# A change to a kernel

A Trainium2 kernel in raw Bass. Each change is traced through the code before it is run; then its result is given, and at the end why.

## The inputs

From the reference program:

~~~python
kernel_name = 'mk_gnn_ffn_d1_gnn_r32_4f9da9'
~~~

The reference program's inputs, by name, type and shape:

~~~text
x: float32 [3125, 256]
src: int32 [53125]
dst: int32 [53125]
L0_gnn_W_self: float32 [256, 256]
L0_gnn_W_neigh: float32 [256, 256]
L0_gnn_b: float32 [256]
L0_ffn_gate_w: float32 [256, 16]
L0_ffn_gate_b: float32 [16]
L0_ffn_w1: float32 [16, 256, 512]
L0_ffn_b1: float32 [16, 512]
L0_ffn_w2: float32 [16, 512, 256]
L0_ffn_b2: float32 [16, 256]
L0_ffn_gamma: float32 [256]
L0_ffn_beta: float32 [256]
~~~

## The kernel

This version passes the check below. Parts that the changes do not touch are left out, as marked.

~~~python
import concourse.bass as bass
from concourse import mybir
from contextlib import ExitStack
N = 3125
D = 256
E = 53125
NEXP = 16
F = 512
EPS = 1e-5
P = 128
KC = D // P
FC = F // P
BT = 125
NB = N // BT
# ... lines 15 to 19 left out
BG = BT // GD
QT = 4
NQ = NSEG * P // QT
NBATCH = -(-NGRP // QT)
BQ = -(-BG // QT)
ORING = 3
FBT = 17
FB_ROUNDS = EW // FBT
FAR = 8192.0
LOW = 1562
UNMATCHED = NSEG * P * P - E
DIV = 4195.0
DIV_BITS = 19
HS = 2 * D + 2
AGGW = N + P
WSS = 16.0
WS1 = 16.0
WS2 = 64.0
NITEM = NEXP + (2 * N - NEXP) // P
SKIP = 1 << 20
ARENA = 8176
# ... lines 41 to 46 stand in the diff
STATS_BEFORE = {2: 2, 9: 3, 15: 4}
WINDOWS_BEFORE = 8
TURN_WINDOWS_BEFORE = 12
TAIL = [2, 4, 6, 6, 4, 3]
TAIL_AT = [sum(TAIL[:q]) for q in range(len(TAIL) + 1)]
NT = len(TAIL)
# ... lines 53 to 58 stand in the diff
    ACT = mybir.ActivationFunctionType
    AX = mybir.AxisListType
    ctx = ExitStack()
    with ctx:
        def sb(name, shape, dt=f32):
            return ctx.enter_context(nc.sbuf_tensor(name, shape, dt))
        def sem(name):
            return ctx.enter_context(nc.semaphore(name))
# ... lines 67 to 70 left out
        z_tab = dram("z_tab", [2 * N, D])
        W1 = sb("W1", [P, NEXP, 2, KC, F], f16)
        W2 = sb("W2", [P, NEXP, 2, FC, D], f16)
# ... lines 74 to 79 stand in the diff
        ident16 = sb("ident16", [P, P], f16)
        iotap = sb("iotap", [P, 1])
        mhalf = sb("mhalf", [P, 8])
        quads = sb("quads", [P, 3])
        quads_eps = sb("quads_eps", [P, 3])
        iota16 = sb("iota16", [P, P], f16)
        ones16 = sb("ones16", [P, P], f16)
        lower16 = sb("lower16", [BT, BT], f16)
        gw = sb("gw", [P, KC, NEXP])
        gb_b = sb("gb_b", [BT, NEXP])
        beta_b = sb("beta_b", [BT, D])
        b1T = sb("b1T", [P, NEXP * FC])
        lg = sb("lg", [BT, NEXP])
        m8 = sb("m8", [BT, 8])
        i8 = sb("i8", [BT, 8], u32)
        val = sb("val", [BT, NB, 2])
        ohs = [sb(f"ohs{v}", [BT, NEXP], f16) for v in range(2)]
        cum = sb("cum", [BT, NEXP], f16)
        tok2 = sb("tok2", [BT, 2])
        ratio = sb("ratio", [BT, NB])
        epsr = sb("epsr", [BT, NB])
        items = sb("items", [1, NITEM + 4], i32)
        tok_of = sb("tok_of", [P, NITEM + 4], i32)
        meta_of = sb("meta_of", [P, NITEM + 4], i32)
        rstds = sb("rstds", [BT, NB])
        irregular = sb("irregular", [1, 1], i32)
        arena = sb("arena", [P, ARENA])
        at = [0]
        def part(words):
            a = at[0]
            at[0] += words
            assert at[0] <= ARENA, at[0]
            return arena[:, a:a + words]
        w1_f = W1[:, :, :, :, :].rearrange("p e s c f -> p (e s c f)").bitcast(f32)
        w2_f = W2[:, :, :, :, :].rearrange("p e s c f -> p (e s c f)").bitcast(f32)
        agg_f = AGG[:, :, :].rearrange("p k c -> p (k c)")
        LASTW = (NEXP - 1) * KC * F
        X = w2_f[0:BT, 0:NB * D].rearrange("p (b d) -> p b d", d=D)
# ... lines 118 to 151 left out
        wsn = scratch(2 * KC * 2 * D // 2).bitcast(f16).rearrange("p (a k d) -> p a k d", a=2, k=KC)
        brow_f = scratch(2 * D)[0:33, :]
        brow = scratch(D)[0:33, :].bitcast(f16)
        bias_one = scratch(64)[0:33, :].bitcast(f16)[:, 0:BT]
        b1rows = scratch(P)[0:NEXP * FC, :]
        hT = [scratch(2 * KC * P // 2).bitcast(f16).rearrange("p (a k t) -> p a k t", a=2, k=KC) for _ in range(4)]
        stats0 = scratch(NB * 6)[0:BT, :].rearrange("p (b s) -> p b s", s=6)
        mv0 = scratch(NB * 2)[0:BT, :].rearrange("p (b s) -> p b s", s=2)
        rstd0, nmr0, *tmp0 = [scratch(NB)[0:BT, :] for _ in range(4)]
        iota_f = scratch(P)
        lower_f = scratch(BT)[0:BT, :]
        fb_node = scratch(FBT)[0:BT, :].bitcast(i32)
        fb_acc = scratch(D + 1)[0:BT, :]
        fb_deg = scratch(2)[0:BT, :]
        fb_f = w2_f[0:BT, NB * D:NB * D + FBT * (D + P // 2)]
        fb_msg = [fb_f[:, u * D:(u + 1) * D].bitcast(f16) for u in range(FBT)]
        fb_sel = [fb_f[:, FBT * D + u * P // 2:FBT * D + (u + 1) * P // 2].bitcast(f16) for u in range(FBT)]
        assert FBT * (D + P // 2) <= NB * D
# ... lines 170 to 172 left out
        row_tok = agg_f[0:BT, AGGW:AGGW + NB * D].bitcast(f16).rearrange("p (b v k c) -> p b v k c", v=2, k=2, c=P)[:, :, 0, :, :]
        row_blk = agg_f[0:BT, AGGW:AGGW + NB * D].bitcast(f16).rearrange("p (b v k c) -> p b v k c", v=2, k=2, c=P)[:, :, 1, :, :]
        HW = part(NB * HS // 2).bitcast(f16).rearrange("p (b w) -> p b w", w=HS)
        edges = part(NQ * QT).bitcast(f16).rearrange("p (q h u) -> p q h u", h=2, u=QT)
        xx = part(2 * D).rearrange("p (a d) -> p a d", d=D)
# ... lines 178 to 186 stand in the diff
        rowi2 = part(2)[0:BT, :].bitcast(i32)
        block1 = part(NB)[0:BT, :]
# ... lines 189 to 206 stand in the diff
        at_e = part(BK * NEXP)[0:BT, :].rearrange("p (b k e) -> p b k e", k=2, e=NEXP)
        eq = part(BK * NITEM // 2)[0:BT, :].bitcast(f16).rearrange("p (j i) -> p j i", i=NITEM)
        itemf = part(BK)[0:BT, :]
        tile_of = part(BK)[0:BT, :].bitcast(i32)
        cnt, ntile, pincl, tile0, upto, scr = [part(NEXP) for _ in range(6)]
        cnti = part(NEXP).bitcast(i32)
# ... lines 213 to 218 left out
        xT = part(2 * 2 * KC * P // 2).bitcast(f16).rearrange("p (s a k t) -> p s a k t", s=2, a=2, k=KC)
# ... lines 220 to 222 left out
        hl = part(2 * F // 2).bitcast(f16).rearrange("p (s t) -> p s t", t=F)
        yo = part(4 * D).rearrange("p (s d) -> p s d", d=D)
        WPLACE = 2 * KC * F + 4 * FC * D
        agg_w = agg_f[:, AFTER_GT:AFTER_GT + WPLACE].bitcast(f16)
        w1e = agg_w[:, 0:4 * KC * F].rearrange("p (s a k f) -> p s a k f", s=2, a=2, k=KC)
        w2e = agg_w[:, 4 * KC * F:2 * WPLACE].rearrange("p (s a c d) -> p s a c d", s=4, a=2, c=FC)
        at[0] = 0
        part(4 * D + 4 * P + 2 * FC + 2 * F + 2 * F + 4 * D)
        wstg3 = arena[:, at[0]:at[0] + KC * F]
        wstg4 = agg_f[:, 0:KC * F]
# ... lines 233 to 264 left out
        PS = ctx.enter_context(nc.psum_tensor("PS", [P, 8, 512], f32))
# ... lines 266 to 270 left out
        p_hw = [PS[0:BT, 2 + v, :] for v in range(4)]
# ... lines 272 to 309 left out
        x_loaded = [sem(f"x_loaded{c}") for c in range(NPRO)]
        x_stats = sem("x_stats")
        rsqrt_steps = sem("rsqrt_steps")
# ... lines 313 to 317 left out
        hw_summed = sem("hw_summed")
# ... lines 319 to 324 left out
        fb_gathered = [sem(f"fb_gathered{u}") for u in range(FBT)]
# ... lines 326 to 333 left out
        loop_open = sem("loop_open")
        oh_ready = sem("oh_ready")
# ... lines 336 to 348 stand in the diff
        xt_lo = sem("xt_lo")
        xx_stored = sem("xx_stored")
        xh_stored = sem("xh_stored")
        xtT_made = sem("xtT_made")
# ... lines 353 to 374 left out
        cols_made = sem("cols_made")
        delta = sem("delta")
# ... lines 377 to 382 stand in the diff
        items_ready = sem("items_ready")
        xs_in = [sem(f"xs_in{s}") for s in range(4)]
# ... lines 385 to 412 left out
        DMA = 16
        def carry(engine):
            engine.sem_inc(waits_passed, 1)
        def counted_link(engine, signal, base):
            n = [0]
            def link(ins, alone=False):
                n[0] += 1
                ins.then_inc(signal, 1)
                engine.wait_ge(signal, base + n[0])
                if alone:
                    carry(engine)
            return link, n
        def rsqrt(v, link, var, tmp, y, eps=None):
# ... lines 426 to 430 left out
            link(v.tensor_scalar(y.bitcast(i32), tmp[1].bitcast(i32), -1.0, float(0x5F3759DF), ALU.mult, ALU.add))
            for c in range(3):
                link(v.scalar_tensor_tensor(tmp[1], y, -0.5, y, ALU.mult, ALU.mult))
                link(v.tensor_tensor(tmp[1], tmp[1], tmp[0], ALU.mult))
                link(v.scalar_tensor_tensor(y, tmp[1], 1.5, y, ALU.add, ALU.mult))
        def rsqrt_column(v, link, var, vs, t, y):
            link(v.scalar_tensor_tensor(vs, quads[0:BT, :], var, quads_eps[0:BT, :], ALU.mult, ALU.add))
            link(v.tensor_scalar(t.bitcast(i32), vs[:, 0:1].bitcast(i32), 1, None, ALU.logical_shift_right))
            link(v.tensor_scalar(y.bitcast(i32), t.bitcast(i32), -1.0, float(0x5F3759DF) - 2.0 ** 31, ALU.mult, ALU.add))
            for c in range(3):
                link(v.scalar_tensor_tensor(t, y, vs[:, c:c + 1], y, ALU.mult, ALU.mult))
                link(v.scalar_tensor_tensor(y, t, 3.0, y, ALU.subtract, ALU.mult))
        def run_item(job, n, ahead, m):
            k = n + ahead
            if m is not None:
# ... lines 446 to 448 left out
        def is_last(j):
            return isinstance(j, int) and j == NB - 1
        def is_late(j):
            return isinstance(j, int) and j >= NB - 2
        def in_end(j):
            return isinstance(j, int) and j >= NB - 3
        def xx_of(j):
            return xx2 if is_last(j) else xx
# ... lines 457 to 464 stand in the diff
                bs = slice(PRO_AT[c], PRO_AT[c + 1])
                for ps in HALVES:
                    sp.dma_start(X[ps, bs, :], x_b[ps, bs, :]).then_inc(x_loaded[c], DMA)
            for t, e in ((gw[:, :, :], gate_w.rearrange("(k p) e -> p k e", p=P)),
                         (gb_b[:, :], gate_b.rearrange("(a d) -> a d", a=1).to_broadcast([BT, NEXP])),
                         (beta_b[:, :], beta.rearrange("(a d) -> a d", a=1).to_broadcast([BT, D])),
                         (b1rows, b1.rearrange("e (c f) -> (e c) f", f=P))):
                sp.dma_start(t, e).then_inc(const_loaded, DMA)
            sp.sem_inc(xx_stored, DMA)
            sp.sem_inc(xh_stored, DMA)
            def xx_store(j):
                sp.wait_ge(x1_ready, j + 1)
                sp.dma_start(out[j * BT:(j + 1) * BT, :], xx_of(j)[0:BT, 0, :]).then_inc(xx_stored, DMA)
            def xh_store(j):
# ... lines 479 to 498 stand in the diff
            xx_store(NB - 1)
            xh_store(NB - 1)
            def xb_load(q):
                bs = slice(TAIL_AT[q], TAIL_AT[q + 1])
                for ps in HALVES:
                    sp.dma_start(xb(bs.start, bs.stop)[ps], out_b[ps, bs, :]).then_inc(xb_loaded[q], DMA)
            sp.wait_ge(last_lo, 2)
            sp.wait_ge(x16_made, 4)
            xb_load(0)
            xb_load(1)
            sp.wait_ge(b2_zeroed, 1)
            for g0 in (0, 32, 64):
                sp.dma_start(b2f[g0:g0 + NEXP, :], b2).then_inc(tail_loaded, DMA)
                sp.dma_start(b2f[g0 + NEXP:g0 + GK, :], beta.rearrange("(a d) -> a d", a=1)).then_inc(tail_loaded, DMA)
            sp.dma_start(gamma_b, gamma.rearrange("(a d) -> a d", a=1).to_broadcast([BT, D])).then_inc(tail_loaded, DMA)
            sp.wait_ge(gates_made, 1)
            xb_load(2)
            xb_load(3)
            sp.wait_ge(w2_copied, NITEM)
            for q in range(4, NT):
                xb_load(q)
            for s in range(4):
                sp.wait_ge(yo_out[s], NITEM // 4 * DMA)
            for q in range(NT):
                bs = slice(TAIL_AT[q], TAIL_AT[q + 1])
                for ps in HALVES:
                    sp.dma_start(Z[ps, bs, :, :], z_b[ps, bs, :, :]).then_inc(z_loaded[q], DMA)
            bs = slice(TAIL_AT[NT - 1], NB)
            sp.wait_ge(out_ready, 1)
            for ps in HALVES:
                sp.dma_start(out_b[ps, bs, :], Y[ps, bs, :]).then_inc(last_stored, DMA)
            sp.wait_ge(last_stored, 2 * DMA)
            sp.wait_ge(out_stored, (NT - 1) * 2 * DMA)
        @block.gpsimd
        def _(pool):
# ... lines 534 to 543 left out
            g.memset(bias_one, 1.0).then_inc(consts_made, 1)
            g.memset(mhalf[:, :], -0.5).then_inc(consts_made, 1)
            g.iota(block1[:, :], [[1, NB]], base=1, channel_multiplier=0, **loose).then_inc(consts_made, 1)
            g.iota(tok2[:, :], [[1, 2]], base=1, channel_multiplier=2, **loose).then_inc(consts_made, 1)
# ... lines 548 to 553 left out
            g.tensor_copy(iota16[:, :], iota_f).then_inc(consts_made, 1)
# ... lines 555 to 557 left out
            def node_scales(c):
                bs = slice(PRO_AT[c], PRO_AT[c + 1])
                y, t0, t1 = rstd0[:, bs], tmp0[0][:, bs], tmp0[1][:, bs]
                link, _ = counted_link(pool, rsqrt_steps, 7 * c)
                pool.wait_ge(x_moments, c + 1)
                link(g.tensor_scalar(t0, mv0[:, bs, 1], EPS, None, ALU.add))
                link(g.tensor_tensor(y, t0, mhalf[0:BT, 0:PRO[c]], ALU.pow))
                link(g.tensor_tensor(t1, y, y, ALU.mult))
                link(g.tensor_tensor(t1, t1, t0, ALU.mult))
                link(g.tensor_scalar(t1, t1, -0.5, 1.5, ALU.mult, ALU.add))
                link(g.tensor_tensor(y, y, t1, ALU.mult))
                link(g.tensor_tensor(t1, mv0[:, bs, 0], y, ALU.mult))
                g.tensor_scalar(nmr0[:, bs], t1, -1.0, None, ALU.mult).then_inc(x_stats, 1)
            node_scales(0)
            pool.wait_ge(starts_made, 1)
            for s in range(NSEG):
# ... lines 574 to 580 stand in the diff
            g.memset(HW[:, :, 2 * D:HS], 1.0).then_inc(cleared, 1)
            pool.wait_ge(flag_ready, 1)
            flag = pool.value_load(irregular[0:1, 0:1], min_val=0, max_val=1)
            with pool.If(flag == 1):
# ... lines 585 to 589 left out
                with pool.Fori(0, NB) as w:
                    with pool.Fori(0, FB_ROUNDS) as r:
                        pool.wait_ge(fb_staged, FB_ROUNDS * w + r + 1)
                        carry(pool)
                        for u in range(FBT):
# ... lines 595 to 600 left out
                g.indirect_dma_start(xsr[:, n % 4, :].bitcast(f16), None, xh_tab[:, :],
                                     bass.IndirectOffsetOnAxis(ap=tok_of[:, n:n + 1], axis=0)).then_inc(xs_in[n % 4], DMA)
            def send(n):
# ... lines 604 to 611 stand in the diff
                g.tensor_tensor(xh[0:BT, 1, :], xt, xh[0:BT, 0, :], ALU.subtract).then_inc(xt_lo, 1)
            pool.wait_ge(tok_of_made, 1)
            pool.wait_ge(xx_stored, (NB + 1) * DMA)
# ... lines 615 to 624 left out
            def row_scales(q):
                s, n = q % 2, TAIL[q]
                y, t0, t1 = rstd3[s][:, 0:n], tmp3[0][:, 0:n], tmp3[1][:, 0:n]
                link, _ = counted_link(pool, scale_steps, 5 * q)
# ... lines 629 to 632 left out
                link(g.tensor_tensor(y, t0, mhalf[0:BT, 0:n], ALU.pow))
# ... lines 634 to 637 left out
            def add_out(q):
                bs = slice(TAIL_AT[q], TAIL_AT[q + 1])
                pool.wait_ge(normed, q + 1)
                pool.wait_ge(xb_loaded[q], 2 * DMA)
                for ps in HALVES:
                    g.dma_start(out_b[ps, bs, :], Y[ps, bs, :], accum_op=ALU.add).then_inc(out_stored, DMA)
# ... lines 644 to 649 left out
        def _(act):
# ... lines 651 to 662 left out
            a.activation(wsn[:, 0, :, :], wsnf, ACT.Copy, scale=WSS).then_inc(wsn_hi, 1)
            for k in range(NB + 3):
                b = k
                if b < NB:
                    if b in PRO_AT:
                        act.wait_ge(x_stats, PRO_AT.index(b) + 1)
                    a.activation(H[:, b, :], X[:, b, :], ACT.Identity, bias=nmr0[:, b:b + 1], scale=rstd0[:, b:b + 1]).then_inc(h_made, 1)
                b = k - 1
                if 0 <= b < NB:
                    act.wait_ge(h_turned, b + 1)
                    if b >= 4:
                        act.wait_ge(hw_summed, b - 3)
                    a.activation(hT[b % 4][:, 0, :, 0:BT], p_hT[b % 2], ACT.Copy).then_inc(hT_hi, 1)
                if b == TURN_WINDOWS_BEFORE + 1:
                    act.wait_ge(edges_turned, 1)
                    for h in range(2):
                        a.activation(edges[:, :, h, :], p_edges[h].rearrange("p (q u) -> p q u", u=QT), ACT.Copy).then_inc(edges_out, 1)
                    a.activation(b1T[:, :], p_b1, ACT.Copy).then_inc(b1_out, 1)
                b = k - 3
                if 0 <= b < NB:
                    act.wait_ge(hw_summed, b + 1)
                    a.activation(HW[0:BT, b, 0:D], p_hw[b % 4][:, D:2 * D], ACT.Copy).then_inc(hw_hi, 1)
            def A_evict(j, s):
# ... lines 686 to 688 left out
                act.wait_ge(tiles_done, BG * j + QT * s + n)
                if j >= 2 and s == 0:
# ... lines 691 to 696 stand in the diff
                a.activation(xh[0:BT, 0, :], xx_of(j)[0:BT, 1, :], ACT.Copy).then_inc(xt_hi, 1)
            def xtT_out(j):
                act.wait_ge(xtT_made, j + 2)
                to, of = (xtT2, p_xT2) if is_last(j) else (xtT, p_xT)
                a.activation(to, of[:, :, 0:BT], ACT.Copy).then_inc(xtT_copied, 1)
# ... lines 702 to 729 stand in the diff
                act.wait_ge(last_loaded, 2 * DMA)
                a.activation(w[:, NEXP - 1, 0, :, :].rearrange("p k f -> p (k f)"), src_f, ACT.Copy, scale=scale).then_inc(last_hi, 1)
            act.wait_ge(delta, 1)
            a.activation(ratio[:, :], ratio[:, :], ACT.Exp).then_inc(ratio_made, 1)
            def x_out(s, m):
# ... lines 735 to 737 left out
                a.activation(xT[:, s % 2, :, :, :], p_x16[s % 2], ACT.Copy).then_inc(x16_copied, 1)
            def relu(s, m):
# ... lines 740 to 743 left out
                for c in range(FC):
                    ins = a.activation(hr[:, s % 2, c * P:(c + 1) * P], p_h[s % 2][:, c * P:(c + 1) * P], ACT.Relu,
                                       bias=b1e[:, s % 2, c:c + 1], scale=1.0 / WS1)
                ins.then_inc(relu_done, 1)
            def high(s, m):
# ... lines 749 to 751 left out
                a.activation(hh[:, s % 2, :], hr[:, s % 2, :], ACT.Copy).then_inc(hi_split, 1)
            def weigh(s, m):
# ... lines 754 to 757 left out
                a.activation(yo[:, s, :], p_y[s % 2], ACT.Copy).then_inc(yo_ready, 1)
# ... lines 759 to 766 left out
            for n in range(-3, NITEM):
                act_step(n)
                if n == 9:
                    act.wait_ge(gates_made, 1)
                    for c in (0, 64):
                        a.activation(G3[:, :, c:c + GK], gates, ACT.Copy).then_inc(g3_hi, 1)
            for lo in range(0, NB, 8):
                hi = min(lo + 8, NB)
                act.wait_ge(gT_made, lo // 8 + 1)
                a.activation(gT[:, lo:hi, 0:BT], p_gT[:, lo:hi, 0:BT], ACT.Copy).then_inc(gT_copied, 1)
# ... lines 777 to 781 left out
            for q in range(NT - 1):
                act.wait_ge(scales_made, q + 1)
                act.wait_ge(centred, q + 1)
                for b in range(TAIL_AT[q], TAIL_AT[q + 1]):
                    c = b - TAIL_AT[q]
                    ins = a.activation(Y[0:BT, b, :], Z[0:BT, b, 0, :], ACT.Copy, scale=rstd3[q % 2][:, c:c + 1])
                ins.then_inc(normed, 1)
        @block.tensor
        def _(pe):
# ... lines 791 to 797 left out
            def turn_h(b):
# ... lines 799 to 801 left out
                for k in range(KC):
                    ins = t.transpose(p_hT[b % 2][:, k, :], H[:, b, k * P:(k + 1) * P], ident[0:BT, 0:BT])
                ins.then_inc(h_turned, 1)
            def project(b):
                pe.wait_ge(hT_lo, b + 1)
# ... lines 807 to 817 stand in the diff
                    for s in range(NSEG):
                        t.transpose(p_edges[h][:, s * P:(s + 1) * P], lokey[:, h, s, :], ident16[:, :])
# ... lines 820 to 832 left out
            pe.sem_inc(xtT_made, 1)
# ... lines 834 to 836 left out
            with pe.If(flag == 1):
                with pe.Fori(0, NB) as w:
                    with pe.Fori(0, FB_ROUNDS) as r:
                        pe.wait_ge(fb_sel_made, FB_ROUNDS * w + r + 1)
                        for u in range(FBT):
# ... lines 842 to 869 left out
            def place(j):
# ... lines 871 to 874 left out
            def turn_xt(j):
                pe.wait_ge(xt_made, j + 1)
# ... lines 877 to 879 left out
                ins.then_inc(xtT_made, 1)
            def gate(j):
# ... lines 882 to 885 left out
                else:
                    pe.wait_ge(logits_out, j + 1)
                    pe.wait_ge(cum_made, j + 1)
                    for k in range(KC):
                        ins = t.matmul(p_lg, xtT[:, k, :], gw[:, k, :], start=(k == 0), stop=(k == KC - 1))
# ... lines 891 to 896 left out
            for i in range(NB):
                for s in range(BQ):
# ... lines 899 to 901 left out
                    if s == 2 and i >= 2:
                        place(i - 2)
# ... lines 904 to 907 left out
            place(NB - 2)
            turn_xt(NB - 1)
            gate(NB - 1)
            place(NB - 1)
            t.matmul(p_cnt, ones16[0:BT, :], cum[:, :], start=True, stop=False)
# ... lines 913 to 919 stand in the diff
                    b, k = divmod(j, 2)
                    t.matmul(p_tok, row_tok[:, b, k, :], eq[:, j, :], start=(j == 0), stop=(j == BK - 1))
                    ins = t.matmul(p_blk, row_blk[:, b, k, :], eq[:, j, :], start=(j == 0), stop=(j == BK - 1))
                ins.then_inc(chunk_done, 1)
            def turn_tok(s, m):
# ... lines 925 to 927 left out
                v = xsr[:, s, :].bitcast(f16).rearrange("p (a k h) -> p a k h", a=2, k=KC)
                for h in range(2):
                    for k in range(KC):
                        ins = t.transpose(p_x16[s % 2][:, h, k, :], v[:, h, k, :], ident16[:, :])
                ins.then_inc(x16_made, 1)
            def up(s, m):
# ... lines 934 to 937 left out
                for c in range(FC):
                    terms = [(wa, xa, k) for wa, xa in ((0, 0), (0, 1), (1, 0)) for k in range(KC)]
                    for y, (wa, xa, k) in enumerate(terms):
                        ins = t.matmul(p_h[s % 2][:, c * P:(c + 1) * P], w1e[:, s % 2, wa, k, c * P:(c + 1) * P],
                                       xT[:, s % 2, xa, k, :], start=(y == 0), stop=(y == len(terms) - 1))
                ins.then_inc(l1_done, 1)
            def down(s, m):
# ... lines 945 to 948 left out
                terms = [(h, wa, c) for h, wa in ((hh, 0), (hh, 1), (hl, 0)) for c in range(FC)]
# ... lines 950 to 975 left out
            def residual(i):
                lo, hi = PIECES[i]
                pe.wait_ge(diag_made, i + 1)
                pe.wait_ge(gT_copied, -(-NB // 8) if i >= 4 else min(-(-hi // 8), -(-NB // 8)))
# ... lines 980 to 986 left out
            def second_expert(i):
                lo, hi = PIECES[i]
# ... lines 989 to 1000 left out
        def _(dve):
# ... lines 1002 to 1017 left out
            def find_rows():
# ... lines 1019 to 1021 left out
                v.tensor_scalar(rows16, drow, float(-LOW), None, ALU.add).then_inc(rows_made, 1)
# ... lines 1023 to 1025 left out
            def find_starts():
# ... lines 1027 to 1031 left out
                v.tensor_scalar(starts, startf, float(E - P), 0.0, ALU.min, ALU.max).then_inc(starts_made, 1)
# ... lines 1033 to 1044 left out
            def hT_low(b):
                dve.wait_ge(hT_hi, b + 1)
                v.tensor_tensor(hT[b % 4][:, 1, :, 0:BT], p_hT[b % 2], hT[b % 4][:, 0, :, 0:BT], ALU.subtract).then_inc(hT_lo, 1)
            def own_row(b):
                dve.wait_ge(hw_hi, b + 1)
                v.scalar_tensor_tensor(own[:, b, :], p_hw[b % 4][:, 0:D], 1.0 / WSS, X[:, b, :], ALU.mult, ALU.add).then_inc(own_made, 1)
            def hw_low(b):
                v.tensor_tensor(HW[0:BT, b, D:2 * D], p_hw[b % 4][:, D:2 * D], HW[0:BT, b, 0:D], ALU.subtract).then_inc(hw_lo, 1)
# ... lines 1053 to 1057 left out
            v.scalar_tensor_tensor(wsn[:, 1, :, :], wsnf, WSS, wsn[:, 0, :, :], ALU.mult, ALU.subtract).then_inc(wsn_made, 1)
            link(v.tensor_scalar(brow, brow_f, WSS, None, ALU.mult))
            v.scalar_tensor_tensor(brow[32:33, :], brow_f[32:33, :], WSS, brow[32:33, :], ALU.mult, ALU.subtract).then_inc(brow_made, 1)
            x_moments_of(1)
            for k in range(NB + 3):
# ... lines 1063 to 1071 left out
                if k == TURN_WINDOWS_BEFORE + 2:
                    dve.wait_ge(edges_out, 1)
                    v.tensor_scalar(irregular[:, :], p_away, float(UNMATCHED), None, ALU.not_equal).then_inc(flag_ready, 1)
            dve.wait_ge(edges_out, 2)
            flag = dve.value_load(irregular[0:1, 0:1], min_val=0, max_val=1)
            with dve.If(flag == 1):
# ... lines 1078 to 1082 left out
                with dve.Fori(0, NB) as w:
# ... lines 1084 to 1088 left out
                    with dve.Fori(0, FB_ROUNDS) as r:
                        dve.wait_ge(fb_added, FB_ROUNDS * w + r + 1)
                        carry(dve)
                        v.tensor_copy(fb_node, srow[:, bass.ds(FBT * r, FBT)]).then_inc(fb_staged, 1)
# ... lines 1093 to 1109 left out
                    v.tensor_scalar(dfar, dfar, float(-BT), None, ALU.add).then_inc(fb_moved, 1)
# ... lines 1111 to 1113 left out
            dve.sem_inc(loop_open, 1)
            def onehots(q):
                if q >= ORING:
                    dve.wait_ge(tiles_done, QT * (q - ORING + 1))
                v.tensor_tensor(oh[q % ORING][:, :, :, :], table[:, :, :].unsqueeze(1).to_broadcast([P, 2, P, QT]),
                                edges[:, q, :, :].unsqueeze(2).to_broadcast([P, 2, P, QT]), ALU.is_equal).then_inc(oh_ready, 1)
            def batches_of(j):
                if j >= NB:
                    return []
                first = -(-BG * j // QT)
                return list(range(first, -(-BG * (j + 1) // QT)))
# ... lines 1125 to 1133 stand in the diff
                link(v.tensor_scalar(deg[:, 0:1], p_deg[j % 2], 1.0, WSS, ALU.max, ALU.mult))
                link(v.reciprocal(deg[:, 1:2], deg[:, 0:1]))
                if not is_last(j):
                    dve.wait_ge(xx_stored, DMA * (j + 1))
# ... lines 1138 to 1153 stand in the diff
            def gate_out(j):
                dve.wait_ge(logits, j + 1)
                v.tensor_tensor(lg[:, :], p_lg2 if is_last(j) else p_lg, gb_b[:, :], ALU.add).then_inc(logits_out, 1)
# ... lines 1157 to 1166 left out
            dve.sem_inc(cols_made, 1)
            v.memset(cum[:, :], 0.0).then_inc(cum_made, 1)
            def pick(j):
                dve.wait_ge(top_out, 2 * j + 4)
                o = oh2[:, j:j + 1, :].rearrange("p b (k e) -> p (b k) e", k=2)
                link(v.tensor_tensor(o, iota16[0:BT, 0:NEXP].unsqueeze(1).to_broadcast([BT, 2, NEXP]),
                                     idx2[:, :].unsqueeze(2).to_broadcast([BT, 2, NEXP]), ALU.is_equal))
                v.tensor_tensor(ohs[is_last(j)][:, :], o[:, 0, :], o[:, 1, :], ALU.add).then_inc(ohs_made, 1)
            def place_rows(j):
                o = oh2[:, j:j + 1, :].rearrange("p b (k e) -> p (b k) e", k=2)
                posi2 = places[:, j:j + 1, :].rearrange("p b k -> p (b k)")
                dve.wait_ge(pos_made, j + 1)
                dve.wait_ge(ohs_made, j + 1)
# ... lines 1180 to 1187 stand in the diff
                for k in range(2):
                    v.tensor_scalar(row_tok[:, j:j + 1, k, :].rearrange("p b c -> p (b c)"), iota16[0:BT, :],
                                    row2[:, k:k + 1], tok2[:, k:k + 1], ALU.is_equal, ALU.mult)
                for k in range(2):
# ... lines 1192 to 1197 stand in the diff
                todo = batches_of(i + 1)
                if i >= 2:
                    gate_out(i - 2)
                    pick(i - 2)
                for q in todo[0:2]:
                    onehots(q)
                if i >= 1:
                    x1_norm(i - 1)
# ... lines 1206 to 1221 stand in the diff
            place_rows(NB - 2)
            gate_out(NB - 1)
            pick(NB - 1)
            dve.wait_ge(top_out, 2 * NB + 2)
            v.tensor_tensor(ratio[:, :], val[:, :, 1], val[:, :, 0], ALU.subtract).then_inc(delta, 1)
# ... lines 1227 to 1232 left out
            v.tensor_scalar(tile_of.rearrange("p (b k) -> p b k", k=2), places, P.bit_length() - 1, None, ALU.logical_shift_right)
            link(v.tensor_tensor_scan(pincl, ones16[:, 0:NEXP], ntile, 0.0, ALU.mult, ALU.add))
            link(v.tensor_tensor(tile0, pincl, ntile, ALU.subtract))
            ohf = oh2.rearrange("p b (k e) -> p b k e", k=2)
            dve.wait_ge(ohs_made, NB)
            link(v.tensor_tensor(at_e, ohf, tile0[0:BT, :].unsqueeze(1).unsqueeze(1).to_broadcast([BT, NB, 2, NEXP]), ALU.mult))
            link(v.tensor_reduce(itemf.rearrange("p (b k) -> p b k", k=2), at_e, AX.X, ALU.add))
            link(v.tensor_tensor(itemf.rearrange("p (b k) -> p b k", k=2), itemf.rearrange("p (b k) -> p b k", k=2), tile_of.rearrange("p (b k) -> p b k", k=2), ALU.add))
            for c in range(NG):
                js = slice(c * CH, (c + 1) * CH)
                v.tensor_tensor(eq[:, js, :], iota16[0:BT, 0:NITEM].unsqueeze(1).to_broadcast([BT, CH, NITEM]),
                                itemf[:, js].unsqueeze(2).to_broadcast([BT, CH, NITEM]), ALU.is_equal).then_inc(eq_made, 1)
                if c == 0:
                    link(v.tensor_scalar(upto, pincl, iotap[:, :], None, ALU.is_le))
                    link(v.tensor_reduce(scr[:, 2:3], upto, AX.X, ALU.add))
                    v.tensor_scalar_min(scr[:, 0:1], scr[:, 2:3], float(NEXP - 1)).then_inc(item_cols, 1)
# ... lines 1249 to 1251 left out
            for c, (w, src_f, scale) in enumerate(((W1, wstg4, WS1), (W2, wstg3, WS2))):
                dve.wait_ge(last_hi, c + 1)
                whl = w[:, NEXP - 1, :, :, :].rearrange("p a k f -> p a (k f)")
                v.scalar_tensor_tensor(whl[:, 1, :], src_f, scale, whl[:, 0, :], ALU.mult, ALU.subtract).then_inc(last_lo, 1)
# ... lines 1256 to 1264 left out
            def gate_rows(part):
# ... lines 1266 to 1275 left out
                if part == 3:
                    link(v.tensor_tensor(rstds[:, :], rstds[:, :], epsr[:, :], ALU.mult))
                    v.tensor_scalar(gates[:, :, NEXP], rstds[:, :], -1.0, None, ALU.mult)
                    v.scalar_tensor_tensor(epsr[:, :], epsr[:, :], EPS, epsr[:, :], ALU.mult, ALU.mult).then_inc(gates_made, 1)
            def gate_low():
                dve.wait_ge(g3_hi, 2)
                v.tensor_tensor(G3[:, :, 32:32 + GK], gates, G3[:, :, 0:GK], ALU.subtract).then_inc(g3_made, 1)
            def load_w(s, m):
# ... lines 1284 to 1286 left out
                v.tensor_copy(w1e[:, s % 2, :, :, :].rearrange("p a k f -> p (a k f)"),
                              W1[:, bass.ds(e, 1), :, :, :].rearrange("p e a k f -> p (e a k f)")).then_inc(w1_copied, 1)
# ... lines 1289 to 1292 left out
                v.tensor_copy(w2e[:, s, :, :, :].rearrange("p a c d -> p (a c d)"),
                              W2[:, bass.ds(e, 1), :, :, :].rearrange("p e a c d -> p (e a c d)")).then_inc(w2_copied, 1)
            def split(s, m):
                n = 4 * m + s
                dve.wait_ge(hi_split, n + 1)
                v.tensor_tensor(hl[:, s % 2, :], hr[:, s % 2, :], hh[:, s % 2, :], ALU.subtract).then_inc(h_split, 1)
            dve.wait_ge(last_lo, 2)
            dve.wait_ge(w_lo, NPIECE)
# ... lines 1301 to 1313 left out
            v.tensor_tensor(b2s[64:96, :], b2f[64:96, :], b2s[64:96, :], ALU.subtract).then_inc(b2_made, 1)
# ... lines 1315 to 1320 left out
            for q in range(NT):
# ... lines 1322 to 1324 left out
                for lo, hi in PIECES:
                    if b0 <= lo < b0 + n:
                        dve.wait_ge(p_made, i + 1)
                        zs = Z[0:BT, lo:hi, 0, :]
                        v.tensor_tensor(zs, zs, p_sum[i % 8][:, 0:hi - lo, :], ALU.add).then_inc(summed, 1)
# ... lines 1330 to 1367 left out
~~~

## The check

Each version is built for the chip and then run in the instruction-level simulator with its race detector on. The run must end, and the outputs must be finite and agree with the reference within bounds. A version can fail by a data race, a semaphore race, a deadlock, NaN or inf, wrong values, a read of memory that it has not written, or a refusal by the build. The simulator fills memory that was never written with NaN and refuses most reads of bytes that still belong to an earlier tile.

## Change 1, to the kernel above

~~~diff
--- before.py
+++ after.py
@@ -41,6 +41,7 @@
 NPIECE = 4 * (NEXP - 1)
 PIECE = KC * F // 2
 FETCH_AHEAD = 6
+STAGES = 4
 PRO = [3, 6, 7, 6, 3]
 PRO_AT = [sum(PRO[:c]) for c in range(len(PRO) + 1)]
 NPRO = len(PRO)
@@ -53,6 +54,8 @@
 PIECES = [(b, min(b + 2, TAIL_AT[q + 1])) for q in range(NT) for b in range(TAIL_AT[q], TAIL_AT[q + 1], 2)]
 GK = NEXP + 1
 PSPLIT = 112
+ROW_SETS = [(0, 5), (5, 10), (10, 15), (15, 20), (20, 23)]
+SET_AT = {hi: c for c, (_, hi) in enumerate(ROW_SETS)}
 def build(nc, x, src, dst, w_self, w_neigh, gnn_b, gate_w, gate_b, w1, b1, w2, b2, gamma, beta, out):
     f32, f16, i32, u32 = mybir.dt.float32, mybir.dt.float16, mybir.dt.int32, mybir.dt.uint32
     ALU = mybir.AluOpType
@@ -74,6 +77,8 @@
         AGG = sb("AGG", [P, KC + 1, AGGW])
         oh_extra = sb("oh_extra", [P, 2, P, QT], f16)[:, :, :, :]
         table = sb("table", [P, P, QT], f16)
+        posf = sb("posf", [BT, NB, 2])
+        rowi = sb("rowi", [BT, 5, 2], i32)
         oh2 = sb("oh2", [BT, NB, 2 * NEXP], f16)[:, :, :]
         places = sb("places", [BT, NB, 2], i32)[:, :, :]
         ident = sb("ident", [P, P])
@@ -178,9 +183,11 @@
         xh = part(D).bitcast(f16).rearrange("p (a d) -> p a d", d=D)
         xtT = part(KC * BT).rearrange("p (k t) -> p k t", t=BT)
         stats = part(6)[0:BT, :]
-        mv = part(2)[0:BT, :]
+        mv = part(4)[0:BT, :].rearrange("p (v s) -> p v s", s=2)
+        nmr = part(2)[0:BT, :]
+        sc = [part(1)[0:BT, :] for _ in range(2)]
         deg = part(2)[0:BT, :]
-        rstd, *tmp = [stats[:, c:c + 1] for c in range(3)]
+        _, *tmp = [stats[:, c:c + 1] for c in range(3)]
         scaled_var = part(3)[0:BT, :]
         picked = part(2 * NEXP)[0:BT, :].rearrange("p (k e) -> p k e", e=NEXP)
         idx2, pos2, row2 = [part(2)[0:BT, :] for _ in range(3)]
@@ -189,18 +196,27 @@
         xx2 = agg_f[:, NB * P // 2:NB * P // 2 + 2 * D].rearrange("p (a d) -> p a d", d=D)
         xtT2 = agg_f[:, NB * P // 2 + 2 * D:NB * P // 2 + 2 * D + KC * BT].rearrange("p (k t) -> p k t", t=BT)
         oh = [oh_extra] + [w1_f[:, LASTW + v * P * QT:LASTW + (v + 1) * P * QT].bitcast(f16).rearrange("p (h j u) -> p h j u", h=2, u=QT) for v in range(2)]
-        stage = [w2_f[:, LASTW + v * PIECE:LASTW + (v + 1) * PIECE] for v in range(2)]
+        def piece_place(n):
+            e, c = divmod(n, 4)
+            w = W1 if c < 2 else W2
+            return w[:, e, :, :, :].rearrange("p a k f -> p a (k f)")[:, :, (c % 2) * PIECE:(c % 2 + 1) * PIECE]
+        def stage_of(n):
+            later = n + STAGES
+            if later >= NPIECE + 2:
+                later = NPIECE + n % 2
+            if later >= NPIECE:
+                later += 2
+            return piece_place(later).bitcast(f32)
         def weight_piece(n):
             e, c = divmod(n, 4)
-            w, t, scale = (W1, w1, WS1) if c < 2 else (W2, w2, WS2)
-            hl = w[:, e, :, :, :].rearrange("p a k f -> p a (k f)")[:, :, (c % 2) * PIECE:(c % 2 + 1) * PIECE]
+            t, scale = (w1, WS1) if c < 2 else (w2, WS2)
             if c < 2:
-                there = t[e, c * P:(c + 1) * P, :]
-                here = stage[n % 2]
+                there = t[e, c * P:(c + 1) * P, :].rearrange("p (a f) -> p a f", a=2)
             else:
                 there = t[e, (c - 2) * 2 * P:(c - 1) * 2 * P, :].rearrange("(c p) d -> p c d", p=P)
-                here = stage[n % 2].rearrange("p (c d) -> p c d", d=D)
-            return hl, scale, there, here
+            place = piece_place(n)
+            hi, lo = [place[:, a, :].rearrange("p (c d) -> p c d", c=2) for a in range(2)]
+            return hi, lo, scale, there, stage_of(n)
         BK = NB * 2
         CH = BK // NG
         at[0] = 1400
@@ -336,13 +352,16 @@
         tiles_done = sem("tiles_done")
         A_out = sem("A_out")
         agg_done = sem("agg_done")
-        w_loaded = [sem(f"w_loaded{v}") for v in range(2)]
+        w_loaded = [sem(f"w_loaded{v}") for v in range(STAGES)]
         w_hi = sem("w_hi")
         w_lo = sem("w_lo")
         last_loaded = sem("last_loaded")
         last_hi = sem("last_hi")
         last_lo = sem("last_lo")
         x1_made = sem("x1_made")
+        mv_made = sem("mv_made")
+        x1_scaled = sem("x1_scaled")
+        late_scaled = sem("late_scaled")
         xt_made = sem("xt_made")
         x1_ready = sem("x1_ready")
         xt_hi = sem("xt_hi")
@@ -377,6 +396,8 @@
         ratio_made = sem("ratio_made")
         diag_r_made = sem("diag_r_made")
         pos_made = sem("pos_made")
+        rows_hot = sem("rows_hot")
+        rows_scaled = sem("rows_scaled")
         counted = sem("counted")
         item_cols = sem("item_cols")
         item_T = sem("item_T")
@@ -457,8 +478,8 @@
         block = ctx.enter_context(nc.Block())
         SLOTS = 3
         def slot_piece(i, r):
-            n = SLOTS * i + r
-            return n if n < NPIECE else None
+            n = SLOTS * (i - 1) + r
+            return n if 0 <= n < NPIECE else None
         @block.sync
         def _(sp):
             for c in range(NPRO):
@@ -479,20 +500,23 @@
                 sp.wait_ge(xt_lo, j + 1)
                 sp.dma_start(xh_tab[j * BT:(j + 1) * BT, :].rearrange("p (a d) -> p a d", a=2), xh[0:BT, :, :]).then_inc(xh_stored, DMA)
             def weight_load(n):
-                if n is None:
+                if n is None or n >= NPIECE:
                     return
-                _, _, there, here = weight_piece(n)
-                if n >= 2:
+                _, _, _, there, here = weight_piece(n)
+                if n >= STAGES:
+                    sp.wait_ge(w_hi, n - STAGES + 1)
+                if n + STAGES >= NPIECE + 2:
                     sp.wait_ge(w_lo, n - 1)
-                sp.dma_start(here, there).then_inc(w_loaded[n % 2], DMA)
-            for i in range(NB):
-                weight_load(slot_piece(i, 0))
-                weight_load(slot_piece(i, 1))
-                if i >= 1:
-                    xx_store(i - 1)
-                weight_load(slot_piece(i, 2))
-                if i >= 1:
-                    xh_store(i - 1)
+                sp.dma_start(here, there).then_inc(w_loaded[n % STAGES], DMA)
+            sp.wait_ge(loop_open, 1)
+            for n in range(STAGES):
+                weight_load(n)
+            for i in range(1, NB):
+                weight_load(STAGES + SLOTS * (i - 1))
+                weight_load(STAGES + SLOTS * (i - 1) + 1)
+                xx_store(i - 1)
+                weight_load(STAGES + SLOTS * (i - 1) + 2)
+                xh_store(i - 1)
             sp.wait_ge(agg_done, NB)
             sp.dma_start(wstg4.rearrange("p (k f) -> p k f", f=F), w1[NEXP - 1, :, :].rearrange("(k p) f -> p k f", p=P)).then_inc(last_loaded, DMA)
             sp.dma_start(wstg3.rearrange("p (c d) -> p c d", d=D), w2[NEXP - 1, :, :].rearrange("(c p) d -> p c d", p=P)).then_inc(last_loaded, DMA)
@@ -574,7 +598,9 @@
                 for win, e in ((dwin, dst), (swin, src)):
                     g.indirect_dma_start(win[:, s, :], None, e.rearrange("(a b) -> a b", b=1),
                                          bass.IndirectOffsetOnAxis(ap=starts[:, s:s + 1], axis=0)).then_inc(win_loaded, DMA)
-            for c in range(1, NPRO):
+                if 1 <= s <= 2:
+                    node_scales(s)
+            for c in range(3, NPRO):
                 node_scales(c)
             for v in range(2):
                 g.memset(AT[v][:, :, BT:P], 0.0).then_inc(cleared, 1)
@@ -604,8 +630,23 @@
                 pool.wait_ge(yo_ready, n + 3)
                 g.indirect_dma_start(z_tab[:, :], bass.IndirectOffsetOnAxis(ap=meta_of[:, n:n + 1], axis=0),
                                      yo[:, n % 4, :], None, bounds_check=2 * N - 1, oob_is_err=False).then_inc(yo_out[n % 4], DMA)
-            for j in (NB - 2, NB - 1):
+            link, _ = counted_link(pool, rsqrt_steps, 7 * NPRO)
+            for j in range(NB):
                 x1, xt = xx_of(j)[0:BT, 0, :], xx_of(j)[0:BT, 1, :]
+                if not is_late(j):
+                    y, m = rstds[:, j:j + 1], mv[:, j % 2, :]
+                    pool.wait_ge(mv_made, j + 1)
+                    link(g.tensor_scalar(sc[0], m[:, 1:2], EPS, None, ALU.add))
+                    link(g.tensor_tensor(y, sc[0], mhalf[0:BT, 0:1], ALU.pow))
+                    link(g.tensor_tensor(sc[1], y, y, ALU.mult))
+                    link(g.tensor_tensor(sc[1], sc[1], sc[0], ALU.mult))
+                    link(g.tensor_scalar(sc[1], sc[1], -0.5, 1.5, ALU.mult, ALU.add))
+                    link(g.tensor_tensor(y, y, sc[1], ALU.mult))
+                    link(g.tensor_tensor(sc[1], m[:, 0:1], y, ALU.mult))
+                    g.tensor_scalar(nmr[:, j % 2:j % 2 + 1], sc[1], -1.0, None, ALU.mult).then_inc(x1_scaled, 1)
+                    pool.wait_ge(xt_made, j + 1)
+                    g.tensor_tensor(x1, x1, beta_b[:, :], ALU.add).then_inc(x1_ready, 1)
+                    continue
                 pool.wait_ge(xt_made, j + 1)
                 g.tensor_tensor(x1, x1, beta_b[:, :], ALU.add).then_inc(x1_ready, 1)
                 pool.wait_ge(xt_hi, j + 1)
@@ -691,6 +732,25 @@
                     act.wait_ge(agg_done, j - 1)
                 a.activation(AT[j % 2][:, :, QT * GD * s:QT * GD * s + n * GD].rearrange("p h (g l) -> p h g l", l=GD),
                              p_A[(BQ * j + s) % 4][:, 0:n * BT].rearrange("p (g h l) -> p h g l", h=NB, l=GD), ACT.Copy).then_inc(A_out, 1)
+            def xt_make(j):
+                if is_late(j):
+                    act.wait_ge(late_scaled, j - NB + 3)
+                else:
+                    act.wait_ge(x1_scaled, j + 1)
+                if not is_last(j):
+                    act.wait_ge(xtT_made, j + 1)
+                    act.wait_ge(xt_lo, j)
+                a.activation(xx_of(j)[0:BT, 1, :], xx_of(j)[0:BT, 0, :], ACT.Identity, bias=nmr[:, j % 2:j % 2 + 1],
+                             scale=rstds[:, j:j + 1]).then_inc(xt_made, 1)
+            def scale_rows(c):
+                lo, hi = ROW_SETS[c]
+                act.wait_ge(rows_hot, c + 1)
+                for k in range(2):
+                    a.activation(row_tok[:, lo:hi, k, :], row_blk[:, lo:hi, k, :], ACT.Copy, scale=tok2[:, k:k + 1])
+                for b in range(lo, hi):
+                    rb = row_blk[:, b, :, :]
+                    ins = a.activation(rb, rb, ACT.Copy, scale=float(b + 1))
+                ins.then_inc(rows_scaled, 1)
             def xt_high(j):
                 act.wait_ge(xt_made, j + 1)
                 act.wait_ge(xh_stored, DMA * (j + 1))
@@ -702,28 +762,34 @@
             def weight_high(n):
                 if n is None:
                     return
-                hl, scale, _, _ = weight_piece(n)
-                act.wait_ge(w_loaded[n % 2], DMA * (n // 2 + 1))
-                a.activation(hl[:, 0, :], stage[n % 2], ACT.Copy, scale=scale).then_inc(w_hi, 1)
+                hi, _, scale, _, stage = weight_piece(n)
+                act.wait_ge(w_loaded[n % STAGES], DMA * (n // STAGES + 1))
+                if n >= STAGES:
+                    act.wait_ge(w_lo, n - STAGES + 1)
+                a.activation(hi, stage, ACT.Copy, scale=scale).then_inc(w_hi, 1)
             act.wait_ge(cleared, 3)
             for s in range(BQ):
                 A_evict(0, s)
             act.wait_ge(loop_open, 1)
             for i in range(NB):
+                weight_high(slot_piece(i, 0))
                 A_evict(i + 1, 0)
                 A_evict(i + 1, 1)
-                weight_high(slot_piece(i, 0))
                 A_evict(i + 1, 2)
+                weight_high(slot_piece(i, 1))
                 A_evict(i + 1, 3)
                 if i >= 1:
+                    xt_make(i - 1)
                     xt_high(i - 1)
-                weight_high(slot_piece(i, 1))
                 A_evict(i + 1, 4)
+                weight_high(slot_piece(i, 2))
                 if i >= 1:
                     xtT_out(i - 1)
                 A_evict(i + 1, 5)
-                weight_high(slot_piece(i, 2))
                 A_evict(i + 1, 6)
+                if i - 1 in SET_AT:
+                    scale_rows(SET_AT[i - 1])
+            xt_make(NB - 1)
             xt_high(NB - 1)
             xtT_out(NB - 1)
             for c, (w, src_f, scale) in enumerate(((W1, wstg4, WS1), (W2, wstg3, WS2))):
@@ -807,11 +873,10 @@
                 if b >= 4:
                     pe.wait_ge(own_made, b - 3)
                     pe.wait_ge(hw_lo, b - 3)
-                t.matmul(p_hw[b % 4], bias_one, brow, start=True, stop=False)
-                terms = [(ha, wa, k) for ha, wa in ((0, 0), (1, 0), (0, 1)) for k in range(KC)]
+                terms = [(ha, wa, k) for ha, wa in ((0, 0), (0, 1), (1, 0)) for k in range(KC)]
                 for y, (ha, wa, k) in enumerate(terms):
-                    ins = t.matmul(p_hw[b % 4], hT[b % 4][:, ha, k, 0:BT], wsn[:, wa, k, :], start=False, stop=(y == len(terms) - 1))
-                ins.then_inc(hw_summed, 1)
+                    t.matmul(p_hw[b % 4], hT[b % 4][:, ha, k, 0:BT], wsn[:, wa, k, :], start=(y == 0), stop=False)
+                t.matmul(p_hw[b % 4][:, 0:D], bias_one, brow[:, 0:D], start=False, stop=True).then_inc(hw_summed, 1)
             def turn_windows():
                 pe.wait_ge(edges_made, 1)
                 for h in range(2):
@@ -913,7 +978,8 @@
             t.matmul(p_cnt, ones16[0:BT, :], ohs[1][:, :], start=False, stop=True).then_inc(counted, 1)
             pe.wait_ge(item_cols, 1)
             t.transpose(p_item, scr[0:NITEM, 0:1], ident[0:NITEM, 0:NITEM]).then_inc(item_T, 1)
-            pe.wait_ge(cols_made, NB + 1)
+            pe.wait_ge(cols_made, 3)
+            pe.wait_ge(rows_scaled, len(ROW_SETS))
             for c in range(NG):
                 pe.wait_ge(eq_made, c + 1)
                 for j in range(c * CH, (c + 1) * CH):
@@ -1125,9 +1191,9 @@
             def weight_low(n):
                 if n is None:
                     return
-                hl, scale, _, _ = weight_piece(n)
+                hi, lo, scale, _, stage = weight_piece(n)
                 dve.wait_ge(w_hi, n + 1)
-                v.scalar_tensor_tensor(hl[:, 1, :], stage[n % 2], scale, hl[:, 0, :], ALU.mult, ALU.subtract).then_inc(w_lo, 1)
+                v.scalar_tensor_tensor(lo, stage, scale, hi, ALU.mult, ALU.subtract).then_inc(w_lo, 1)
             def x1_norm(j):
                 x1, xt = xx_of(j)[0:BT, 0, :], xx_of(j)[0:BT, 1, :]
                 dve.wait_ge(agg_done, j + 1)
@@ -1138,16 +1204,14 @@
                 v.scalar_tensor_tensor(x1, p_x1[j % 2], deg[:, 1:2], own[:, j, :], ALU.mult, ALU.add).then_inc(x1_made, 1)
                 dve.wait_ge(x1_made, j + 1)
                 link(v.bn_stats(stats, x1))
-                link(v.bn_aggr(mv, stats))
-                rsqrt_column(v, link, mv[:, 1:2], scaled_var, tmp[0], rstd)
-                if not is_last(j):
-                    dve.wait_ge(xtT_made, j + 1)
-                    dve.wait_ge(xt_lo, j)
-                v.tensor_scalar(xt, x1, mv[:, 0:1], rstd, ALU.subtract, ALU.mult).then_inc(xt_made, 1)
-                link(v.tensor_copy(rstds[:, j:j + 1], rstd))
-                if not is_late(j):
-                    dve.wait_ge(xt_made, j + 1)
-                    v.tensor_tensor(x1, x1, beta_b[:, :], ALU.add).then_inc(x1_ready, 1)
+                if j >= 2 and not is_late(j):
+                    dve.wait_ge(x1_scaled, j - 1)
+                v.bn_aggr(mv[:, j % 2, :], stats).then_inc(mv_made, 1)
+                if is_late(j):
+                    dve.wait_ge(mv_made, j + 1)
+                    dve.wait_ge(x1_scaled, j - 1 if j - 1 < NB - 2 else NB - 2)
+                    rsqrt_column(v, link, mv[:, j % 2, 1:2], scaled_var, tmp[0], rstds[:, j:j + 1])
+                    v.scalar_tensor_tensor(nmr[:, j % 2:j % 2 + 1], mv[:, j % 2, 0:1], -1.0, rstds[:, j:j + 1], ALU.mult, ALU.mult).then_inc(late_scaled, 1)
             def xt_low(j):
                 dve.wait_ge(xt_hi, j + 1)
                 v.tensor_tensor(xh[0:BT, 1, :], xx_of(j)[0:BT, 1, :], xh[0:BT, 0, :], ALU.subtract).then_inc(xt_lo, 1)
@@ -1180,8 +1244,11 @@
                 link(v.tensor_tensor(picked[:, :, :], o, p_pos.unsqueeze(1).to_broadcast([BT, 2, NEXP]), ALU.mult))
                 if not is_last(j):
                     v.tensor_tensor(cum[:, :], cum[:, :], ohs[0][:, :], ALU.add).then_inc(cum_made, 1)
+                if not is_late(j):
+                    link(v.tensor_reduce(posf[:, j:j + 1, :].rearrange("p b k -> p (b k)"), picked[:, :, :], AX.X, ALU.add))
+                    return
                 link(v.tensor_reduce(pos2[:, :], picked[:, :, :], AX.X, ALU.add))
-                dve.wait_ge(cols_made, j + 1)
+                dve.wait_ge(cols_made, j - NB + 3)
                 link(v.tensor_copy(posi2, pos2[:, :]))
                 link(v.tensor_scalar(rowi2[:, :], posi2, P - 1, None, ALU.bitwise_and))
                 link(v.tensor_copy(row2[:, :], rowi2[:, :]))
@@ -1192,6 +1259,14 @@
                     ins = v.tensor_scalar(row_blk[:, j:j + 1, k, :].rearrange("p b c -> p (b c)"), iota16[0:BT, :],
                                           row2[:, k:k + 1], block1[:, j:j + 1], ALU.is_equal, ALU.mult)
                 ins.then_inc(cols_made, 1)
+            def row_set(c):
+                bs = slice(*ROW_SETS[c])
+                n = bs.stop - bs.start
+                link(v.tensor_copy(places[:, bs, :], posf[:, bs, :]))
+                link(v.tensor_scalar(rowi[:, 0:n, :], places[:, bs, :], P - 1, None, ALU.bitwise_and))
+                link(v.tensor_copy(posf[:, bs, :], rowi[:, 0:n, :]))
+                v.tensor_tensor(row_blk[:, bs, :, :], iota16[0:BT, :].unsqueeze(1).unsqueeze(1).to_broadcast([BT, n, 2, P]),
+                                posf[:, bs, :].unsqueeze(3).to_broadcast([BT, n, 2, P]), ALU.is_equal).then_inc(rows_hot, 1)
             for q in batches_of(0):
                 onehots(q)
             for i in range(NB):
@@ -1206,16 +1281,20 @@
                 weight_low(slot_piece(i, 0))
                 for q in todo[2:4]:
                     onehots(q)
+                weight_low(slot_piece(i, 1))
+                for q in todo[4:5]:
+                    onehots(q)
                 if i >= 2:
                     place_rows(i - 2)
-                for q in todo[4:5]:
+                if i - 1 in SET_AT:
+                    row_set(SET_AT[i - 1])
+                for q in todo[5:6]:
                     onehots(q)
-                weight_low(slot_piece(i, 1))
+                weight_low(slot_piece(i, 2))
                 if i >= 1 and not is_late(i - 1):
                     xt_low(i - 1)
-                for q in todo[5:]:
+                for q in todo[6:]:
                     onehots(q)
-                weight_low(slot_piece(i, 2))
             gate_out(NB - 2)
             pick(NB - 2)
             x1_norm(NB - 1)
~~~

### Trace

1. Hunks in order.
 - STAGES = 4, ROW_SETS and SET_AT are added.
 - `posf` and `rowi` are new SBUF. `mv` gets two slots, and `nmr` and `sc` are new arena words.
 - `stage` is replaced by `stage_of(n)`, the place of a later piece in W1/W2. `weight_piece` returns hi, lo, scale, there, stage.
 - `w_loaded` has 4 semaphores. mv_made, x1_scaled, late_scaled, rows_hot and rows_scaled are new.
 - `slot_piece` becomes 3*(i-1)+r.
 - SP: the load loop and its waits are rewritten.
 - Pool: node_scales moves, and the scales of x1 and the beta add are done for all j.
 - ACT: xt_make and scale_rows are added, and the weight slots move.
 - PE: the bias matmul comes last and on D columns. The wait on cols_made becomes 3, and a rows_scaled wait is added.
 - DVE: weight_low, x1_norm, place_rows, row_set and the slot order change.

2. Shapes of the staging. A piece place is `[:, :, (c % 2) * PIECE:...]` with PIECE = 2*512//2 = 512, so [128, 2, 512] f16. Bitcast, it is [128, 2, 256] f32. `there` for w1 is [128, 512] split into a=2, f=256. For w2 it is [128, 2, 256]. The hi and lo views are [128, 2, 256]. All four shapes agree.

3. Where do the stages land? n=0 gives place 4 and n=55 gives 59. n=56: later=60, plus 2 is 62. n=57: 63. n=58: 62 >= 62, so 60+0, then 62. n=59: 63. Places 60 and 61 (W1 of expert 15) hold the `oh` ring and are skipped. Pieces 56/58 share place 62, and 57/59 share 63.

4. Is a stage overwritten before both readers finish? high(n) writes the hi half of place n, which holds the stage of n-4. It waits `w_lo, n - STAGES + 1`, so low(n-4) is done, and low(n-4) itself waited for high(n-4). low(n) waits `w_hi, n + 1`, which follows that. The two lines order the place.

5. Does the first DMA into W2 hit X? Loads 2 and 3 write places 6 and 7, words 1024..2047 of W2, which are X blocks 4..7. SP waits `loop_open`, raised by DVE after the prologue. own_row(7) signals own_made; PE waits it at project(11), and DVE later waits for hw_hi, which depends on that. The early X reads are behind loop_open. Lines 118 to 151 are left out, so other tenants of W1 cannot be checked.

6. The SP waits, by trip. For n >= 4 the load waits w_hi n-3. For n+4 >= 62, that is n=58 and 59, it also waits `sp.wait_ge(w_lo, n - 1)`: 57 and 58.
 Trip i=1: load 4 waits w_hi 1 (piece 0, ACT trip 1, slot 0). Load 5 waits w_hi 2 (piece 1, trip 1). xx_store(0) waits x1_ready 1, from Pool after xt_made 1. Load 6 waits w_hi 3 (piece 2, trip 1, after xt_high(0), which the seed of xh_stored lets pass). No cycle here.
 Trip i=10: loads 31, 32, 33 wait w_hi 28, 29, 30, which are pieces 27, 28, 29. slot_piece(10, r) is 27+r, so the same trip. Load 32 sits ahead of xx_store(9) and needs piece 28, an ACT slot before xt_make(9). This is fine.

7. Trip i=19: `STAGES + SLOTS * (i - 1)` is 4+54 = 58. Load 58 waits w_lo 57, which is low(56). slot_piece(19, 2) = 56, so DVE trip 19, last slot. Before it DVE runs x1_norm(18), waiting xx_stored 16*19: the seed plus stores 0..17, and xx_store(17) was issued in SP trip 18. ACT high(56) comes after xt_high(18), which needs xh_stored 16*19, the seed plus xh_store 0..17, also issued. Load 58 passes.

8. Does load 59 pass, the second load of trip 19? It waits w_lo 58, meaning low(57) is done. 3*(i-1)+r = 57 gives i=20, r=0, so low(57) belongs to DVE trip 20. In program order SP has `weight_load(... + 1)` first and then `xx_store(i - 1)`, so xx_store(18) is behind this wait.
 DVE trip 20 runs gate_out(18), pick(18), two onehots, then `x1_norm(i - 1)` = x1_norm(19), and only then `weight_low(slot_piece(i, 0))`. x1_norm(19) has, since 19 is not last, `dve.wait_ge(xx_stored, DMA * (j + 1))` = 16*20. The increments are the seed `sp.sem_inc(xx_stored, DMA)` and one per store, so 20 of them need stores 0..18.
 xx_store(18) has not been issued. So SP waits for DVE's low(57), and DVE waits for SP's store 18.

9. Could a seed or another increment break the ring? The later wait `pool.wait_ge(xx_stored, (NB + 1) * DMA)` counts one seed and 25 stores, so there is no spare. For w_lo, DVE later waits `w_lo, NPIECE` = 60, one per piece, and high(n)'s waits use the same unseeded count. In-order queues let neither engine go past. The cycle holds on every schedule.

10. nmr slot j%2 is rewritten by Pool after it waited xt_made for the earlier j, and for j that are not late mv slot reuse waits `x1_scaled, j - 1`. For j=23 and 24 DVE writes nmr after xt_low(j-2), which waited xt_hi, itself behind xt_make(j-2). sc is reused after xt_made, which stands behind x1_scaled.
 row_set(0) runs at i=6, after place_rows(4). ACT scale_rows waits rows_hot. cols_made: one seed plus late rows 23 and 24 gives 3, matching PE. row_blk scaled by up to 23 is exact in fp16.
 The bias matmul accumulates on columns 0..255 that the first term, with start, has already written. The arena grows by 6 words; parts of its sum are left out, so the total cannot be formed.

11. Weighing. The steps above found no race or illegal operand before trip 19. The cycle of step 8 is certain: SP at load 59 on w_lo 58, DVE at x1_norm(19) on xx_stored 320. The forecast is a hang in the main loop, with the other engines starved behind it.

Verdict before the run: it deadlocks (chance of passing: 3 in 100).

### Result

The version was refused by the build.

~~~text
AssertionError: ran out of SBUF while allocating tensor arena (dt.float32[128, 8176]); need 32704B, have 32668B (base=196676, top=229344)
  line 1444, in kernel: build(nc, *args)
  line 111, in build: arena = sb("arena", [P, ARENA])
  line 67, in sb: return ctx.enter_context(nc.sbuf_tensor(name, shape, dt))
~~~

## Why change 1 failed

Another version passed the same check. Against the failing version (the hunks that bear on the fault; 3 others are left out):

~~~diff
--- before.py
+++ after.py
@@ -78,7 +78,6 @@
         oh_extra = sb("oh_extra", [P, 2, P, QT], f16)[:, :, :, :]
         table = sb("table", [P, P, QT], f16)
         posf = sb("posf", [BT, NB, 2])
-        rowi = sb("rowi", [BT, 5, 2], i32)
         oh2 = sb("oh2", [BT, NB, 2 * NEXP], f16)[:, :, :]
         places = sb("places", [BT, NB, 2], i32)[:, :, :]
         ident = sb("ident", [P, P])
@@ -190,6 +189,7 @@
         _, *tmp = [stats[:, c:c + 1] for c in range(3)]
         scaled_var = part(3)[0:BT, :]
         picked = part(2 * NEXP)[0:BT, :].rearrange("p (k e) -> p k e", e=NEXP)
+        rowi = picked.rearrange("p k e -> p (k e)")[:, 0:10].bitcast(i32).rearrange("p (b k) -> p b k", k=2)
         idx2, pos2, row2 = [part(2)[0:BT, :] for _ in range(3)]
         rowi2 = part(2)[0:BT, :].bitcast(i32)
         block1 = part(NB)[0:BT, :]
@@ -478,8 +478,13 @@
         block = ctx.enter_context(nc.Block())
         SLOTS = 3
         def slot_piece(i, r):
-            n = SLOTS * (i - 1) + r
-            return n if 0 <= n < NPIECE else None
+            if i < 1 or i > 21:
+                return None
+            if i == 20:
+                return NPIECE - 3 if r == 0 else None
+            if i == 21:
+                return NPIECE - 3 + r if r > 0 else None
+            return SLOTS * (i - 1) + r
         @block.sync
         def _(sp):
             for c in range(NPRO):
@@ -508,14 +513,19 @@
                 if n + STAGES >= NPIECE + 2:
                     sp.wait_ge(w_lo, n - 1)
                 sp.dma_start(here, there).then_inc(w_loaded[n % STAGES], DMA)
+            def next_load(i, r):
+                n = STAGES + SLOTS * (i - 1) + r
+                if i == 21 and r < 2:
+                    return NPIECE - 2 + r
+                return n if n < NPIECE - 2 else None
             sp.wait_ge(loop_open, 1)
             for n in range(STAGES):
                 weight_load(n)
             for i in range(1, NB):
-                weight_load(STAGES + SLOTS * (i - 1))
-                weight_load(STAGES + SLOTS * (i - 1) + 1)
+                weight_load(next_load(i, 0))
+                weight_load(next_load(i, 1))
                 xx_store(i - 1)
-                weight_load(STAGES + SLOTS * (i - 1) + 2)
+                weight_load(next_load(i, 2))
                 xh_store(i - 1)
             sp.wait_ge(agg_done, NB)
             sp.dma_start(wstg4.rearrange("p (k f) -> p k f", f=F), w1[NEXP - 1, :, :].rearrange("(k p) f -> p k f", p=P)).then_inc(last_loaded, DMA)
~~~

The build stops at `arena = sb("arena", [P, ARENA])`. The message gives the rule and the numbers: 32704 B needed (8176 × 4), 32668 B left (229344 − 196676), so 36 B per partition are missing.

`ARENA` does not change. What raised the base are the two new tensors allocated ahead of the arena: `posf = sb("posf", [BT, NB, 2])`, 25 × 2 × 4 = 200 B, and `rowi = sb("rowi", [BT, 5, 2], i32)`, 5 × 2 × 4 = 40 B. Together they add 240 B before any padding, and the overrun is 36 B. The passing kernel made the same arena allocation and fitted because neither tensor stood before it.

The repair deletes the separate `rowi` and takes it as a view of ten words of `picked`, already inside the arena. That frees at least 40 B, more than the missing 36. `posf` stays. This cures the overrun by reuse.

A second fault lies behind it, not run. Load 59 waits for `w_lo` 58 ahead of `xx_store(18)`, while the DVE needs that store in `x1_norm(19)` before low(57). The passing version does not have it: `next_load` holds loads 58 and 59 until trip 21, while `slot_piece` keeps piece 57 in trip 20, after store 18 has been issued in trip 19.

On a chip. The build refuses this version, so no program exists and nothing reaches a chip.

The trace in hindsight. The space check in step 10 went wrong. It counted six words inside the arena and stopped at "the total cannot be formed". Those words fall under the fixed `ARENA` and cannot move the allocation. The growth that mattered was `posf` and `rowi`, named in step 1 and never sized. Step 1 also misstates one hunk: Pool adds beta for all j, but it makes the scales of x1 only for j that are not late; for 23 and 24 the DVE makes them, as step 10 itself assumes.

The printed `sb` shapes, with `rowi` and without `arena`, add up to 179834 B. With the 16 KiB scratch of the Trainium skill's SBUF page and 32704 B of arena that makes 228922 of 229376 B. Only 454 B remain before padding, so 240 new bytes called for a byte count. That raw sum still fits; the remaining difference from the reported base of 196676 is likely padding or unprinted allocation.

Steps 7 to 9 recount correctly, but a cycle in the program cannot be met before the build ends.

Step 10 also passed over `scale_rows`: its copies into `row_tok` read `row_blk`, then `a.activation(rb, rb, ...)` overwrites it with no wait between. Whether the detector would object was not run.

To carry over. When a change adds separately allocated SBUF tensors ahead of a large fixed arena, sum every printed allocation in bytes with the 16 KiB scratch, and treat a remainder of a few hundred bytes as a real risk of refusal, to be weighed before any run-time fault.
